# A change to a kernel

A Trainium2 kernel in raw Bass. Each change is traced through the code before it is run; then its result is given, and at the end why.

## The inputs

From the reference program:

~~~python
kernel_name = 'mk_conv_preact_d2_conv_nchw512_r4_0ec2b3'
~~~

The reference program's inputs, by name, type and shape:

~~~text
x: float32 [8, 128, 16, 16]
L0_conv_w_qkv: float32 [384, 128]
L0_conv_w_gate: float32 [4, 128]
L0_conv_b_gate: float32 [4]
L1_conv_W_qkv: float32 [128, 128]
L1_conv_b_qkv: float32 [128]
L1_conv_W_proj: float32 [128, 128]
L1_conv_b_proj: float32 [128]
~~~

## The kernel

This version passes the check below. Lines that stand in the diff are not repeated here, as marked.

~~~python
from contextlib import ExitStack
import concourse.bass as bass
from concourse import mybir
P = 128
B, H, W = 8, 16, 16
N = H * W
DIL = (1, 2, 4, 8)
ND = len(DIL)
CD = P // ND
HEADS = 2
HD = CD // HEADS
KK = 9
PHASES = 2
SLOTS = B // PHASES
QP = N // 4
QR = H // 4
GC = 4
H1 = 4
HD1 = P // H1
PAD = [d if d < 4 else 0 for d in DIL]
ROWS = [H + 2 * p for p in PAD]
EPS = 1e-5
SCALE0 = float(HD) ** -0.5
SCALE1 = float(N) ** -0.5
CENTRE_FIRST = (1, 0, 2)
# ... lines 26 to 36 stand in the diff
    return sorted((x for x in every if x not in taken), key=lambda x: (chain[x[0]] + START[x[1]], x[1]))
F32 = mybir.dt.float32
# ... lines 39 to 45 stand in the diff
    return max(0, -co), min(W, W - co), co
def pieces(s):
    d = DIL[s]
    if PAD[s]:
        return [(3, 0, 1, 0, 0, 0, d, H)]
    return [(1, 1, 0, 0, 0, 0, 0, H), (2, 0, 2, d, -d, 0, d, H - d)]
def row_offsets(s, j):
    if PAD[s]:
        return 0, 3
    return (0 if QR * j >= DIL[s] else 1), (3 if QR * j + DIL[s] < H else 2)
def additions(s):
    pairs = [(3 * ci + 1, 3 * ci + ri) for ci, ri in ((1, 0), (0, 0), (1, 2), (0, 2), (2, 0))]
    pairs += [(4, 1), (7, 8), (4, 7)]
    after = [None, None, 0, 1, None, 3, 4, 6]
# ... lines 60 to 66 stand in the diff
    ro = (ri - 1) * DIL[s]
    return max(0, -ro), min(H, H - ro)
def view(t, offset, dims):
    return bass.AP(t, offset, [[t[:].ap[0][0], P]] + [list(x) for x in dims if x[1] > 1])
def build(nc, x, wpack, consts, selc, out):
    with ExitStack() as ctx:
        def sb(name, shape):
            return ctx.enter_context(nc.sbuf_tensor(name, shape, F32))
        def sem(name):
            return ctx.enter_context(nc.semaphore(name))
        xt = sb("xt", [P, B, N])
        xn = sb("xn", [P, B, N])
        wp = sb("wp", [P, W_END])
        cs = sb("cs", [P, C_END])
        sel = sb("sel", [P, 4, ND, P])
        q = sb("q", [P, ND, PHASES, N])
        k = [sb(f"k{s}", [P, PHASES, ROWS[s], W]) for s in range(ND)]
        v = [sb(f"v{s}", [P, PHASES, ROWS[s], W]) for s in range(ND)]
        qk = [sb(f"qk{s}", [P, KK, N]) for s in range(ND)]
        pv = [sb(f"pv{s}", [P, KK, N]) for s in range(ND)]
        acc = sb("acc", [P, PHASES, ND, N])
        shifted = sb("shifted", [P, KK, QP])
        expd = sb("expd", [P, KK, QP])
        prob = sb("prob", [P, PHASES, KK, QP])
# ... lines 91 to 99 stand in the diff
        mhalf = sb("mhalf", [P, B])
        rstd = sb("rstd", [P, B])
        nbias = sb("nbias", [P, B])
        warm = sb("warm", [P, 1])
        pooled = sb("pooled", [P, B])
        pexp = sb("pexp", [P, PHASES, P])
        glog = sb("glog", [P, PHASES, ND])
        gsh = sb("gsh", [P, PHASES, ND])
        gex = sb("gex", [P, PHASES, ND])
        gpick = sb("gpick", [P, PHASES, ND])
        gmax = sb("gmax", [P, PHASES])
        gsum = sb("gsum", [P, PHASES])
        grec = sb("grec", [P, PHASES])
        gsel = sb("gsel", [P, PHASES])
        gate = sb("gate", [P, PHASES])
        x1 = sb("x1", [P, B, N])
        xn1 = sb("xn1", [P, GROUPS, GB, N])
        pT = sb("pT", [P, GROUPS, GB * 2, P])
        amax = sb("amax", [P, GROUPS, GB])
        ash = sb("ash", [P, GROUPS, GB, HD1])
        aex = sb("aex", [P, GROUPS, GB, HD1])
        asum = sb("asum", [P, GROUPS, GB])
        arec = sb("arec", [P, GROUPS, GB])
# ... lines 123 to 144 stand in the diff
        rstd_ready = sem("rstd_ready")
        xn_ready = sem("xn_ready")
        xn_act_ready = sem("xn_act_ready")
        pexp_ready = sem("pexp_ready")
        glog_ready = sem("glog_ready")
        gshift_ready = sem("gshift_ready")
        gexp_ready = sem("gexp_ready")
        proj_ready = sem("proj_ready")
        proj_copied = sem("proj_copied")
        qk_ready = sem("qk_ready")
        scores_ready = sem("scores_ready")
        shift_ready = sem("shift_ready")
        exp_ready = sem("exp_ready")
        prob_ready = sem("prob_ready")
        spread_ready = sem("spread_ready")
        pv_ready = sem("pv_ready")
# ... lines 161 to 167 stand in the diff
        att_ready = sem("att_ready")
        ashift_ready = sem("ashift_ready")
        aexp_ready = sem("aexp_ready")
# ... lines 171 to 178 stand in the diff
        ident = cs[:, C_ID:C_ID + P]
        def group(g):
            first = PHASES * GB * (g % 2) + g // 2
            return slice(first, first + PHASES * (GB - 1) + 1, PHASES)
        def batch(g, i):
            return group(g).start + PHASES * i
        tiles = [(kind, s) for s in range(ND) for kind in (0, 1)] + [(2, s) for s in range(ND)]
        def operands(ph, s, n, target, slot):
            ci, ri = divmod(slot, 3)
            c0, c1, _ = columns(DIL[s], ci)
            r0, r1 = valid_rows(s, ri)
            def rect(t):
                return t.rearrange("p (r c) -> p r c", c=W)[:, r0:r1, c0:c1]
            o = rect(acc[:, ph, s, :] if target == 4 else pv[s][:, target, :])
            a = rect(pv[s][:, 4, :]) if n == 0 and PAD[s] else o
            return o, a, rect(pv[s][:, slot, :])
        block = ctx.enter_context(nc.Block())
        @block.sync
        def _(sp):
# ... lines 198 to 203 stand in the diff
            for n in range(B):
                b = batch(n // GB, n % GB)
                sp.wait_ge(out_ready, n + 1)
                sp.dma_start(out[b], x1[:, b, :]).then_inc(out_stored, 16)
            sp.wait_ge(out_stored, 16 * B)
        @block.gpsimd
        def _(pool):
            nc.gpsimd.memset(mhalf[:], -0.5).then_inc(mhalf_set, 1)
            nc.gpsimd.memset(sel[:], 0.0).then_inc(sel_zeroed, 1)
            for s in range(ND):
                if PAD[s]:
                    for t in (k[s], v[s]):
                        for r in (0, PAD[s] + H):
                            last = nc.gpsimd.memset(t[:, :, r:r + PAD[s], :], 0.0)
            last.then_inc(halo_zeroed, 1)
            pool.wait_ge(var_ready, 1)
            pool.wait_ge(mhalf_set, 1)
            nc.gpsimd.tensor_tensor(rstd[:], gvar[:], mhalf[:], ALU.pow).then_inc(rstd_ready, 1)
            def rsqrt(g):
                pool.wait_ge(var_ready, g + 2)
                nc.gpsimd.tensor_tensor(rstd[:, group(g)], gvar[:, group(g)], mhalf[:, group(g)],
                                        ALU.pow).then_inc(rstd_ready, 1)
            base = 0
            for ph in range(PHASES):
                for s in range(POOL_SUMS[ph]):
                    for n, (target, slot, after) in enumerate(additions(s)):
                        chunk = 12 * ph + 3 * s + ADD_NEEDS[n]
                        if n == 0 or ADD_NEEDS[n] > ADD_NEEDS[n - 1]:
                            pool.wait_ge(pv_ready, chunk)
                        if after is not None:
                            pool.wait_ge(added, base + after + 1)
                        o, a, b = operands(ph, s, n, target, slot)
                        nc.gpsimd.tensor_tensor(o, a, b, ALU.add).then_inc(added, 1)
                        if ph == 1 and (s, n) in RSQRT_AFTER:
                            rsqrt(RSQRT_AFTER.index((s, n)))
                    base += ADDS
            for g in range(len(RSQRT_AFTER), GROUPS):
# ... lines 241 to 250 stand in the diff
                                     scale=rstd[:, b:b + 1]).then_inc(xn_act_ready, 1)
            act.wait_ge(halo_zeroed, 1)
            for n, (kind, s) in enumerate(tiles):
                act.wait_ge(proj_ready, n + 1)
                src = ps[:, PROJ_BANKS[n % len(PROJ_BANKS)], :]
                if kind == 0:
                    nc.scalar.copy(q[:, s, :, :], src.rearrange("p (h n) -> p h n", h=PHASES)).then_inc(proj_copied, 1)
# ... lines 258 to 288 stand in the diff
        def _(dve):
            settled = [0]
            def link(ins):
                settled[0] += 1
                ins.then_inc(dve_settled, 1)
                dve.wait_ge(dve_settled, settled[0])
            for s, d in enumerate(DIL):
                t = qk[s][:].rearrange("p (a i) (r c) -> p a (i r) c", i=3, c=W)
                nc.vector.memset(t[:, 0, :, 0:d], 0.0)
                last = nc.vector.memset(t[:, 2, :, W - d:W], 0.0)
            link(last)
            for s, d in enumerate(DIL):
                if not PAD[s]:
                    t = qk[s][:].rearrange("p (a i) n -> p a i n", i=3)
# ... lines 303 to 319 stand in the diff
                link(nc.vector.tensor_tensor(gsq[:, bs], gst[:, bs, 0], gst[:, bs, 0], ALU.mult))
                nc.vector.scalar_tensor_tensor(out=gvar[:, bs], in0=gst[:, bs, 1], scalar=EPS, in1=gsq[:, bs],
                                               op0=ALU.add, op1=ALU.subtract).then_inc(var_ready, 1)
            def norm_bias(bs, g):
                dve.wait_ge(rstd_ready, g + 1)
# ... lines 325 to 331 stand in the diff
            for b in range(B):
# ... lines 333 to 339 stand in the diff
                nc.vector.tensor_copy(dst, view(pooled, ph, [[0, P // (SLOTS * HEADS)], [PHASES, SLOTS], [0, HEADS]])
# ... lines 341 to 347 stand in the diff
                nc.vector.tensor_tensor(gsh[:], glog[:], view(gmax, 0, [[1, PHASES], [0, ND]]),
                                        ALU.subtract).then_inc(gshift_ready, 1)
            def gate_pick():
                dve.wait_ge(gexp_ready, 1)
                link(nc.vector.tensor_reduce(gsum[:], gex[:], AX.X, ALU.add))
                link(nc.vector.reciprocal(grec[:], gsum[:]))
                link(nc.vector.tensor_tensor(gpick[:], gex[:], view(cs, C_DIL, [[0, PHASES], [1, ND]]), ALU.mult))
                link(nc.vector.tensor_reduce(gsel[:], gpick[:], AX.X, ALU.add))
                link(nc.vector.tensor_tensor(gate[:], gsel[:], grec[:], ALU.mult))
            def multiply_qk(ph, s, ci):
                if ph == 0:
                    dve.wait_ge(proj_copied, 2 * s + 2)
                elif ci == 0:
                    dve.wait_ge(scores_ready, s + 1)
                c0, c1, co = columns(DIL[s], ci)
                for n, ri, dri, r0, dr, a0, da, rows in pieces(s):
                    o = view(qk[s], (3 * ci + ri) * N + r0 * W + c0, [[dri * N + dr * W, n], [W, rows], [1, c1 - c0]])
                    a = view(q, (s * PHASES + ph) * N + r0 * W + c0, [[dr * W, n], [W, rows], [1, c1 - c0]])
                    b = view(k[s], (ph * ROWS[s] + a0) * W + c0 + co, [[da * W, n], [W, rows], [1, c1 - c0]])
                    last = nc.vector.tensor_tensor(o, a, b, ALU.mult)
                if ci == 2:
# ... lines 369 to 378 stand in the diff
                link(nc.vector.tensor_reduce(ssum[:], view(expd, 0, [[1, QP], [QP, KK]]), AX.X, ALU.add))
                link(nc.vector.reciprocal(srec[:], ssum[:]))
                nc.vector.scalar_tensor_tensor(out=prob[:, ph, :, :], in0=expd[:], scalar=gate[:, ph:ph + 1],
                                               in1=view(srec, 0, [[0, KK], [1, QP]]), op0=ALU.mult, op1=ALU.mult
                                               ).then_inc(prob_ready, 1)
            def multiply_pv(ph, s, part):
                ci = CENTRE_FIRST[part]
                c = 12 * ph + 3 * s + part
                if c == 0:
                    dve.wait_ge(proj_copied, len(tiles))
                dve.wait_ge(spread_ready, c + 1)
                if ph and part == 0:
                    dve.wait_ge(added, ADDS * (s + 1))
                c0, c1, co = columns(DIL[s], ci)
                nc_ = c1 - c0
                for n, ri, dri, r0, dr, a0, da, rows in pieces(s):
                    o = view(pv[s], (3 * ci + ri) * N + r0 * W + c0, [[dri * N + dr * W, n], [W, rows], [1, nc_]])
                    if ci == 1 and n == 1:
                        o = view(acc, (ph * ND + s) * N, [[W, rows], [1, nc_]])
                    a = view(ps, 1024 * (c % 2) + 64 * r0 + W * ri + c0, [[W * dri + 64 * dr, n], [64, rows], [1, nc_]])
                    b = view(v[s], (ph * ROWS[s] + a0) * W + c0 + co, [[da * W, n], [W, rows], [1, nc_]])
                    last = nc.vector.tensor_tensor(o, a, b, ALU.mult)
                last.then_inc(pv_ready, 1)
            def add_neighbours(ph, s):
                done = ADDS * (s - POOL_SUMS[ph])
                for n, (target, slot, after) in enumerate(additions(s)):
                    if n == 0 or ADD_NEEDS[n] > ADD_NEEDS[n - 1]:
                        dve.wait_ge(pv_ready, 12 * ph + 3 * s + ADD_NEEDS[n])
                    if after is not None:
                        dve.wait_ge(dve_added, done + after + 1)
                    o, a, b = operands(ph, s, n, target, slot)
# ... lines 410 to 429 stand in the diff
            def attention_divide(g):
                dve.wait_ge(aexp_ready, g + 1)
                link(nc.vector.tensor_reduce(asum[:, g], aex[:, g], AX.X, ALU.add))
                link(nc.vector.reciprocal(arec[:, g], asum[:, g]))
                link(nc.vector.tensor_tensor(anorm[:, g], aex[:, g], view(arec, GB * g, [[1, GB], [0, HD1]]), ALU.mult))
                nc.vector.tensor_tensor(ablk[:, g].rearrange("p i (h e) -> p i h e", h=H1),
                                        view(anorm, GB * HD1 * g, [[HD1, GB], [0, H1], [1, HD1]]),
# ... lines 437 to 452 stand in the diff
                    multiply_qk(0, s, ci)
            gate_shift()
            for ci in range(3):
                multiply_qk(1, 0, ci)
            gate_pick()
            softmax_shift(0)
            multiply_qk(1, 1, 0)
            softmax_divide(0)
            multiply_qk(1, 1, 1)
            multiply_qk(1, 1, 2)
            for c in range(12):
# ... lines 464 to 470 stand in the diff
            for c in range(12):
                multiply_pv(1, c // 3, c % 3)
                if c % 3 == 2 and c // 3 >= POOL_SUMS[1]:
                    add_neighbours(1, c // 3)
                for step, g in DVE_BETWEEN.get(c, ()):
                    steps[step](g)
            for step, g in order(DVE_CHAIN, DVE_BETWEEN):
                steps[step](g)
        @block.tensor
# ... lines 480 to 488 stand in the diff
                if n >= len(PROJ_BANKS):
                    pe.wait_ge(proj_copied, n - len(PROJ_BANKS) + 1)
                w0 = W_QKV + P * kind + CD * s
                for j in range(SLOTS):
                    if n == 0:
                        done = [b for b in range(2 * j + 2) if b in NORM_ON_ACT]
                        if done:
                            pe.wait_ge(xn_act_ready, len(done))
                        pe.wait_ge(xn_ready, 2 * j + 2 - len(done))
                    last = mm(ps[32 * j:32 * j + 32, bank, :], wp[:, w0:w0 + CD],
                              xn[:, 2 * j:2 * j + 2, :].rearrange("p h n -> p (h n)"))
                last.then_inc(proj_ready, 1)
            def gate_logits():
                pe.wait_ge(pexp_ready, PHASES)
                pe.wait_ge(var_ready, 1)
                for ph in range(PHASES):
                    last = mm(ps[:, ST, 32 + ND * ph:32 + ND * ph + ND], pexp[:, ph, :], wp[:, W_GATE:W_GATE + ND])
# ... lines 506 to 515 stand in the diff
                last.then_inc(scores_ready, 1)
            def spread(ph, s):
                if s == 0:
                    pe.wait_ge(prob_ready, ph + 1)
                    pe.wait_ge(proj_copied, len(tiles))
                for part, ci in enumerate(CENTRE_FIRST):
                    c = 12 * ph + 3 * s + part
                    if c >= 2:
                        pe.wait_ge(pv_ready, c - 1)
                    c0, c1, _ = columns(DIL[s], ci)
                    for j in range(4):
                        i0, i1 = row_offsets(s, j)
                        dims = lambda slot, row: [[slot, i1 - i0], [row, QR], [1, c1 - c0]]
                        o = view(ps, 1024 * (c % 2) + 64 * QR * j + W * i0 + c0, dims(W, 64))
                        m = view(prob, (ph * KK + 3 * ci + i0) * QP + c0, dims(QP, W))
                        last = mm(o, sel[:, j, s, :], m)
                    last.then_inc(spread_ready, 1)
            def restore(g):
                ph, first = g // 2, GB * (g % 2)
                if g % 2 == 0:
                    pe.wait_ge(added, ADDS * sum(POOL_SUMS[:ph + 1]))
                    if POOL_SUMS[ph] < ND:
                        pe.wait_ge(dve_added, ADDS * (ND - POOL_SUMS[ph]))
                if g == 0:
                    pe.wait_ge(shift_ready, PHASES)
                if g == 2:
                    pe.wait_ge(pv_ready, 12 * PHASES)
                for i in range(GB):
                    for s in range(ND):
                        last = mm(ps[32 * s:32 * s + 32, FIRST_BANK[g], N * i:N * i + N],
# ... lines 546 to 562 stand in the diff
                for i in range(GB):
# ... lines 564 to 604 stand in the diff
                for step, g in PE_BETWEEN.get(s, ()):
                    steps[step](g)
            for step, g in order(PE_CHAIN, PE_BETWEEN):
                steps[step](g)
def kernel(**inputs):
    import numpy as np
    import concourse.bacc as bacc
# ... lines 612 to 622 stand in the diff
    reduce_ = np.zeros((P, ND, 32), np.float32)
# ... lines 624 to 630 stand in the diff
    for s in range(ND):
        selc[:, s, :] = score[:, None] == 8 * s + head_of
    arrays = {"x_dram": np.ascontiguousarray(get("x").reshape(B, P, N)),
              "wpack_dram": np.ascontiguousarray(wpack), "consts_dram": np.ascontiguousarray(consts),
              "selc_dram": selc}
    nc = bacc.Bacc("TRN2", target_bir_lowering=False, num_devices=1)
    args = [nc.dram_tensor(n, a.shape, mybir.dt.from_np(a.dtype), kind="ExternalInput").ap() for n, a in arrays.items()]
    out = nc.dram_tensor("out_dram", (B, P, N), F32, kind="ExternalOutput").ap()
    build(nc, *args, out)
    r = run_bass_kernel_spmd(nc, [arrays], core_ids=[0])
    return r.results[0]["out_dram"].reshape(B, P, H, W)
~~~

## The check

Each version is built for the chip and then run in the instruction-level simulator with its race detector on. The run must end, and the outputs must be finite and agree with the reference within bounds. A version can fail by a data race, a semaphore race, a deadlock, NaN or inf, wrong values, a read of memory that it has not written, or a refusal by the build. The simulator fills memory that was never written with NaN and refuses most reads of bytes that still belong to an earlier tile.

## Change 1, to the kernel above

~~~diff
--- before.py
+++ after.py
@@ -26,11 +26,11 @@
 GB = 2
 GROUPS = B // GB
 NORM_ON_ACT = (1, 3, 5)
-DVE_BETWEEN = {8: ((0, 0),), 9: ((0, 1),), 10: ((1, 0),), 11: ((1, 1), (2, 0))}
-PE_BETWEEN = {2: ((0, 0), (0, 1)), 3: ((1, 0), (1, 1))}
-RSQRT_AFTER = ((1, 4), (1, 7))
-PE_CHAIN, DVE_CHAIN, ACT_CHAIN = (0, 2, 7, 9, 13, 15, 17), (1, 3, 5, 8, 10, 12, 18), (6, 11, 14, 16)
-START = (0, 2, 5, 8)
+DVE_BETWEEN = {2: ((0, 0),), 4: ((0, 1),), 6: ((1, 0),), 7: ((2, 0),), 8: ((1, 1),), 10: ((2, 1),)}
+PE_BETWEEN = {0: ((0, 0),), 1: ((0, 1), (1, 0)), 2: ((1, 1), (2, 0)), 3: ((2, 1),)}
+RSQRT_AFTER = ((1, 3), (2, 0))
+PE_CHAIN, DVE_CHAIN, ACT_CHAIN = (0, 3, 8, 10, 12, 16, 18), (1, 4, 6, 13, 15, 19), (2, 7, 9, 11, 14, 17)
+START = (0, 2, 11, 14)
 def order(chain, between=()):
     every = [(step, g) for step in range(len(chain)) for g in range(GROUPS)]
     taken = [x for xs in dict(between).values() for x in xs]
@@ -39,7 +39,7 @@
 ALU = mybir.AluOpType
 ACT = mybir.ActivationFunctionType
 AX = mybir.AxisListType
-W_QKV, W_GATE, W_1, W_1T, W_PT, W_B1, W_BP, W_B1R, W_BG, W_END = 0, 384, 388, 516, 644, 772, 773, 774, 902, 906
+W_QKV, W_GATE, W_1T, W_PT, W_B1, W_BP, W_BG, W_END = 0, 384, 388, 516, 644, 645, 646, 650
 C_ID, C_GRP, C_RED, C_BLK, C_DIL, C_END = 0, 128, 256, 384, 512, 516
 def columns(d, ci):
     co = (ci - 1) * d
@@ -60,7 +60,7 @@
     return [(t, a, f) for (t, a), f in zip(pairs, after)]
 ADDS = len(additions(0))
 ADD_NEEDS = (1, 2, 2, 2, 3, 3, 3, 3)
-POOL_SUMS = (ND, 2)
+POOL_SUMS = (ND, 3)
 def valid_rows(s, ri):
     if PAD[s]:
         return 0, H
@@ -91,9 +91,8 @@
         smax = sb("smax", [P, QP])
         ssum = sb("ssum", [P, QP])
         srec = sb("srec", [P, QP])
-        bst = sb("bst", [P, B, 6])
-        mv = sb("mv", [P, B, 2])
-        msq = sb("msq", [P, B])
+        sums = sb("sums", [P, B, 2])
+        sums1 = sb("sums1", [P, B, 2])
         gst = sb("gst", [P, B, 2])
         gsq = sb("gsq", [P, B])
         gvar = sb("gvar", [P, B])
@@ -123,22 +122,24 @@
         anorm = sb("anorm", [P, GROUPS, GB, HD1])
         ablk = sb("ablk", [P, GROUPS, GB, P])
         mT = sb("mT", [P, GROUPS, GB, P])
-        mwT = sb("mwT", [P, GROUPS, GB, P])
-        obias = sb("obias", [P, GROUPS, GB])
+        p1 = sb("p1", [P, GROUPS, GB, N])
         ps = ctx.enter_context(nc.psum_tensor("ps", [P, 8, 512], F32))
-        SC = 4
+        SC = (4, 6)
         ST = 7
         PROJ_BANKS = (0, 1, 2, 3, 6)
+        IDLE_BANK = 5
         FIRST_BANK, SECOND_BANK = (4, 6, 0, 2), (5, 7, 1, 3)
         x_loaded = [sem(f"x_loaded{i}") for i in range(4)]
         w_loaded = sem("w_loaded")
         c_loaded = sem("c_loaded")
+        grp_loaded = sem("grp_loaded")
         sel_zeroed = sem("sel_zeroed")
         sel_loaded = sem("sel_loaded")
         halo_zeroed = sem("halo_zeroed")
         dve_settled = sem("dve_settled")
         mhalf_set = sem("mhalf_set")
-        stats_ready = sem("stats_ready")
+        sum_ready = sem("sum_ready")
+        square_ready = sem("square_ready")
         gstats_ready = sem("gstats_ready")
         nbias_ready = sem("nbias_ready")
         var_ready = sem("var_ready")
@@ -161,7 +162,6 @@
         added = sem("added")
         dve_added = sem("dve_added")
         restored = sem("restored")
-        obias_ready = sem("obias_ready")
         xn1_ready = sem("xn1_ready")
         pT_ready = sem("pT_ready")
         pT_copied = sem("pT_copied")
@@ -171,8 +171,8 @@
         ablk_ready = sem("ablk_ready")
         mT_ready = sem("mT_ready")
         mT_copied = sem("mT_copied")
-        mwT_ready = sem("mwT_ready")
-        mwT_copied = sem("mwT_copied")
+        p1_ready = sem("p1_ready")
+        p1_copied = sem("p1_copied")
         fin_ready = sem("fin_ready")
         out_ready = sem("out_ready")
         out_stored = sem("out_stored")
@@ -198,6 +198,7 @@
             xv = x.rearrange("b c n -> c b n")
             for i in range(4):
                 sp.dma_start(xt[:, 2 * i:2 * i + 2, :], xv[:, 2 * i:2 * i + 2, :]).then_inc(x_loaded[i], 16)
+            sp.dma_start(wp[:], wpack).then_inc(w_loaded, 16)
             sp.wait_ge(sel_zeroed, 1)
             for j in range(4):
                 sp.dma_start(sel[32 * j:32 * j + 32, j, :, :], selc).then_inc(sel_loaded, 16)
@@ -241,10 +242,16 @@
                 rsqrt(g)
         @block.scalar
         def _(act):
-            act.dma_start(wp[:], wpack).then_inc(w_loaded, 16)
-            act.dma_start(cs[:], consts).then_inc(c_loaded, 16)
+            act.dma_start(cs[:, C_GRP:C_GRP + P], consts[:, C_GRP:C_GRP + P]).then_inc(grp_loaded, 16)
             act.wait_ge(mhalf_set, 1)
             nc.scalar.activation(warm[:], mhalf[:, 0:1], ACT.Exp)
+            for b in range(B):
+                if b % 2 == 0:
+                    act.wait_ge(x_loaded[b // 2], 16)
+                nc.scalar.activation(xn1[:, b // GB, b % GB, :], xt[:, b, :], ACT.Square,
+                                     accum_out=sums[:, b, 1:2]).then_inc(square_ready, 1)
+            act.dma_start(cs[:, C_ID:C_ID + P], consts[:, C_ID:C_ID + P]).then_inc(c_loaded, 16)
+            act.dma_start(cs[:, C_RED:C_END], consts[:, C_RED:C_END]).then_inc(c_loaded, 16)
             act.wait_ge(nbias_ready, 1)
             for b in NORM_ON_ACT:
                 nc.scalar.activation(xn[:, b, :], xt[:, b, :], ACT.Identity, bias=nbias[:, b:b + 1],
@@ -258,31 +265,41 @@
                 else:
                     dst = (k, v)[kind - 1][s][:, :, PAD[s]:PAD[s] + H, :]
                     nc.scalar.copy(dst, src.rearrange("p (h r c) -> p h r c", h=PHASES, c=W)).then_inc(proj_copied, 1)
-            act.wait_ge(gshift_ready, 1)
-            nc.scalar.activation(gex[:], gsh[:], ACT.Exp).then_inc(gexp_ready, 1)
+                if n == 9:
+                    act.wait_ge(gshift_ready, 1)
+                    nc.scalar.activation(gex[:], gsh[:], ACT.Exp).then_inc(gexp_ready, 1)
             for ph in range(PHASES):
                 act.wait_ge(shift_ready, ph + 1)
                 if ph:
                     act.wait_ge(prob_ready, ph)
                 nc.scalar.activation(expd[:], shifted[:], ACT.Exp, scale=SCALE0).then_inc(exp_ready, 1)
+            def squares(g):
+                for i in range(GB):
+                    b = batch(g, i)
+                    act.wait_ge(sum_ready, B + GB * g + i + 1)
+                    nc.scalar.activation(pT[:, g, 2 * i:2 * i + 2, :].rearrange("p t n -> p (t n)"), x1[:, b, :],
+                                         ACT.Square, accum_out=sums1[:, b, 1:2]).then_inc(square_ready, 1)
             def norm(g):
                 act.wait_ge(nbias_ready, g + 2)
                 for i in range(GB):
                     b = batch(g, i)
                     nc.scalar.activation(xn1[:, g, i, :], x1[:, b, :], ACT.Identity, bias=nbias[:, b:b + 1],
                                          scale=rstd[:, b:b + 1]).then_inc(xn1_ready, 1)
+            def copy_projection(g):
+                act.wait_ge(p1_ready, g + 1)
+                nc.scalar.activation(p1[:, g].rearrange("p i n -> p (i n)"), ps[:, FIRST_BANK[g], :], ACT.Identity,
+                                     bias=wp[:, W_B1:W_B1 + 1]).then_inc(p1_copied, 1)
+            def copy_pT(g):
+                act.wait_ge(pT_ready, g + 1)
+                nc.scalar.copy(pT[:, g].rearrange("p a n -> p (a n)"), ps[:, SECOND_BANK[g], :]).then_inc(pT_copied, 1)
             def attention_exp(g):
                 act.wait_ge(ashift_ready, g + 1)
                 nc.scalar.activation(aex[:, g], ash[:, g], ACT.Exp, scale=SCALE1).then_inc(aexp_ready, 1)
             def copy_fused(g):
                 act.wait_ge(mT_ready, g + 1)
-                nc.scalar.copy(mT[:, g], ps[:, FIRST_BANK[g], 0:GB * P].rearrange("p (i n) -> p i n", i=GB)
+                nc.scalar.copy(mT[:, g], ps[:, SECOND_BANK[g], 0:GB * P].rearrange("p (i n) -> p i n", i=GB)
                                ).then_inc(mT_copied, 1)
-            def copy_fused_projection(g):
-                act.wait_ge(mwT_ready, g + 1)
-                nc.scalar.copy(mwT[:, g], ps[:, SECOND_BANK[g], 0:GB * P].rearrange("p (i n) -> p i n", i=GB)
-                               ).then_inc(mwT_copied, 1)
-            steps = (norm, attention_exp, copy_fused, copy_fused_projection)
+            steps = (squares, norm, copy_projection, copy_pT, attention_exp, copy_fused)
             for step, g in order(ACT_CHAIN):
                 steps[step](g)
         @block.vector
@@ -303,17 +320,6 @@
                     nc.vector.memset(t[:, :, 0, 0:d * W], 0.0)
                     last = nc.vector.memset(t[:, :, 2, (H - d) * W:N], 0.0)
             link(last)
-            def channel_stats(src, bs):
-                for b in range(B)[bs]:
-                    if src is xt and b % 2 == 0:
-                        dve.wait_ge(x_loaded[b // 2], 16)
-                    last = nc.vector.bn_stats(bst[:, b, :], src[:, b, :])
-                link(last)
-                for b in range(B)[bs]:
-                    last = nc.vector.bn_aggr(mv[:, b, :], bst[:, b, :])
-                link(last)
-                link(nc.vector.tensor_tensor(msq[:, bs], mv[:, bs, 0], mv[:, bs, 0], ALU.mult))
-                nc.vector.tensor_tensor(mv[:, bs, 1], mv[:, bs, 1], msq[:, bs], ALU.add).then_inc(stats_ready, 1)
             def group_variance(bs, n, bank, g):
                 dve.wait_ge(gstats_ready, g + 1)
                 link(nc.vector.tensor_copy(gst[:, bs, :], ps[:, bank, 0:2 * n].rearrange("p (b t) -> p b t", t=2)))
@@ -325,7 +331,10 @@
                 nc.vector.scalar_tensor_tensor(out=nbias[:, bs], in0=gst[:, bs, 0], scalar=-1.0, in1=rstd[:, bs],
                                                op0=ALU.mult, op1=ALU.mult).then_inc(nbias_ready, 1)
             every = slice(0, B)
-            channel_stats(xt, every)
+            for b in range(B):
+                if b % 2 == 0:
+                    dve.wait_ge(x_loaded[b // 2], 16)
+                nc.vector.tensor_reduce(sums[:, b, 0:1], xt[:, b, :], AX.X, ALU.add).then_inc(sum_ready, 1)
             group_variance(every, B, ST, 0)
             norm_bias(every, 0)
             dve.wait_ge(nbias_ready, 1)
@@ -333,7 +342,8 @@
                 if b not in NORM_ON_ACT:
                     nc.vector.tensor_scalar(xn[:, b, :], xt[:, b, :], rstd[:, b:b + 1], nbias[:, b:b + 1],
                                             ALU.mult, ALU.add).then_inc(xn_ready, 1)
-            link(nc.vector.tensor_tensor(pooled[:], mv[:, :, 0], rstd[:], ALU.mult))
+            link(nc.vector.scalar_tensor_tensor(out=pooled[:], in0=sums[:, :, 0], scalar=1.0 / N, in1=rstd[:],
+                                                op0=ALU.mult, op1=ALU.mult))
             link(nc.vector.tensor_tensor(pooled[:], pooled[:], nbias[:], ALU.add))
             for ph in range(PHASES):
                 dst = pexp[:, ph, :].rearrange("p (i j h) -> p i j h", j=SLOTS, h=HEADS)
@@ -341,7 +351,6 @@
                                       ).then_inc(pexp_ready, 1)
             def gate_shift():
                 dve.wait_ge(glog_ready, 1)
-                bg = wp[:, W_BG:W_BG + ND]
                 link(nc.vector.tensor_tensor(glog[:], ps[:, ST, 32:32 + PHASES * ND].rearrange("p (h s) -> p h s", s=ND),
                                              view(wp, W_BG, [[0, PHASES], [1, ND]]), ALU.add))
                 link(nc.vector.tensor_reduce(gmax[:], glog[:], AX.X, ALU.max))
@@ -369,10 +378,10 @@
                     last.then_inc(qk_ready, 1)
             def softmax_shift(ph):
                 dve.wait_ge(scores_ready, ND * (ph + 1))
-                link(nc.vector.tensor_reduce(smax[:], view(ps, 512 * SC, [[1, QP], [QP, KK]]), AX.X, ALU.max))
+                link(nc.vector.tensor_reduce(smax[:], view(ps, 512 * SC[ph], [[1, QP], [QP, KK]]), AX.X, ALU.max))
                 if ph:
                     dve.wait_ge(exp_ready, ph)
-                nc.vector.tensor_tensor(shifted[:], view(ps, 512 * SC, [[QP, KK], [1, QP]]),
+                nc.vector.tensor_tensor(shifted[:], view(ps, 512 * SC[ph], [[QP, KK], [1, QP]]),
                                         view(smax, 0, [[0, KK], [1, QP]]), ALU.subtract).then_inc(shift_ready, 1)
             def softmax_divide(ph):
                 dve.wait_ge(exp_ready, ph + 1)
@@ -410,20 +419,18 @@
                     nc.vector.tensor_tensor(o, a, b, ALU.add).then_inc(dve_added, 1)
             def first_residual(g):
                 dve.wait_ge(restored, g + 1)
-                link(nc.vector.tensor_tensor(x1[:, group(g), :], xt[:, group(g), :],
-                                             ps[:, FIRST_BANK[g], :].rearrange("p (i n) -> p i n", i=GB), ALU.add))
-                channel_stats(x1, group(g))
+                for i in range(GB):
+                    b = batch(g, i)
+                    nc.vector.scalar_tensor_tensor(out=x1[:, b, :], in0=ps[:, FIRST_BANK[g], N * i:N * i + N], scalar=1.0,
+                                                   in1=xt[:, b, :], op0=ALU.mult, op1=ALU.add,
+                                                   accum_out=sums1[:, b, 0:1]).then_inc(sum_ready, 1)
             def second_variance(g):
                 group_variance(group(g), GB, SECOND_BANK[g], g + 1)
             def second_norm_bias(g):
                 norm_bias(group(g), g + 1)
-            def copy_pT(g):
-                dve.wait_ge(pT_ready, g + 1)
-                nc.vector.tensor_tensor(pT[:, g], ps[:, FIRST_BANK[g], :].rearrange("p (a n) -> p a n", n=P),
-                                        view(wp, W_B1R, [[0, 2 * GB], [1, P]]), ALU.add).then_inc(pT_copied, 1)
             def attention_shift(g):
                 dve.wait_ge(att_ready, g + 1)
-                att = ps[:, SECOND_BANK[g], 0:GB * HD1].rearrange("p (i e) -> p i e", e=HD1)
+                att = ps[:, FIRST_BANK[g], 0:GB * HD1].rearrange("p (i e) -> p i e", e=HD1)
                 link(nc.vector.tensor_reduce(amax[:, g], att, AX.X, ALU.max))
                 nc.vector.tensor_tensor(ash[:, g], att, view(amax, GB * g, [[1, GB], [0, HD1]]),
                                         ALU.subtract).then_inc(ashift_ready, 1)
@@ -437,16 +444,13 @@
                                         view(cs, C_BLK, [[0, GB], [HD1, H1], [1, HD1]]),
                                         ALU.mult).then_inc(ablk_ready, 1)
             def second_residual(g):
-                dve.wait_ge(mwT_ready, g + 1)
-                link(nc.vector.tensor_scalar(obias[:, g], ps[:, FIRST_BANK[g], GB * P:GB * P + GB],
-                                             wp[:, W_BP:W_BP + 1], None, ALU.add))
                 dve.wait_ge(fin_ready, g + 1)
                 for i in range(GB):
                     b = batch(g, i)
-                    nc.vector.scalar_tensor_tensor(out=x1[:, b, :], in0=ps[:, SECOND_BANK[g], N * i:N * i + N],
-                                                   scalar=obias[:, g, i:i + 1], in1=x1[:, b, :], op0=ALU.add,
+                    nc.vector.scalar_tensor_tensor(out=x1[:, b, :], in0=ps[:, FIRST_BANK[g], N * i:N * i + N],
+                                                   scalar=wp[:, W_BP:W_BP + 1], in1=x1[:, b, :], op0=ALU.add,
                                                    op1=ALU.add).then_inc(out_ready, 1)
-            steps = (first_residual, second_variance, second_norm_bias, copy_pT, attention_shift, attention_divide,
+            steps = (first_residual, second_variance, second_norm_bias, attention_shift, attention_divide,
                      second_residual)
             for s in range(ND):
                 for ci in range(3):
@@ -464,7 +468,7 @@
                 multiply_pv(0, c // 3, c % 3)
                 if c < 6:
                     multiply_qk(1, 2 + c // 3, c % 3)
-                if c == 7:
+                if c == 8:
                     softmax_shift(1)
                 if c == 9:
                     softmax_divide(1)
@@ -480,9 +484,17 @@
         def _(pe):
             def mm(o, w, m, start=True, stop=True):
                 return nc.tensor.matmul(o, w, m, start=start, stop=stop)
-            pe.wait_ge(c_loaded, 16)
-            pe.wait_ge(stats_ready, 1)
-            mm(ps[:, ST, 0:2 * B], cs[:, C_GRP:C_GRP + P], mv[:].rearrange("p b t -> p (b t)")).then_inc(gstats_ready, 1)
+            def keep_clock(n):
+                for _ in range(n):
+                    mm(ps[:, IDLE_BANK, 0:N], xt[:, 0, 0:P], xt[:, 0, :])
+            pe.wait_ge(x_loaded[0], 16)
+            keep_clock(3)
+            pe.wait_ge(grp_loaded, 16)
+            pe.wait_ge(sum_ready, B)
+            pe.wait_ge(square_ready, B)
+            mm(ps[:, ST, 0:2 * B], cs[:, C_GRP:C_GRP + P], sums[:].rearrange("p b t -> p (b t)")).then_inc(gstats_ready, 1)
+            keep_clock(4)
+            pe.wait_ge(w_loaded, 16)
             def project(n):
                 kind, s = tiles[n]
                 bank = PROJ_BANKS[n % len(PROJ_BANKS)]
@@ -506,10 +518,13 @@
                 last.then_inc(glog_ready, 1)
             def sum_scores(ph, s):
                 if s == 0 and ph:
-                    pe.wait_ge(shift_ready, ph)
+                    pe.wait_ge(proj_copied, 10)
+                    pe.wait_ge(gshift_ready, 1)
+                if s == 0 and ph == 0:
+                    pe.wait_ge(c_loaded, 32)
                 pe.wait_ge(qk_ready, ND * ph + s + 1)
                 w = cs[:, C_RED + 32 * s:C_RED + 32 * s + 32]
-                for a, b, bank in ((0, 8, SC), (8, 9, SC + 1)):
+                for a, b, bank in ((0, 8, SC[ph]), (8, 9, SC[ph] + 1)):
                     for j in range(4):
                         last = mm(ps[32 * j:32 * j + 32, bank, 0:(b - a) * QP].rearrange("p (o n) -> p o n", n=QP), w,
                                   qk[s][:, a:b, QP * j:QP * j + QP], start=(s == 0), stop=(s == ND - 1))
@@ -546,17 +561,21 @@
                                   ident[:, 32 * (first + i):32 * (first + i) + 32], acc[:, ph, s, :])
                 last.then_inc(restored, 1)
             def group_stats(g):
-                pe.wait_ge(stats_ready, g + 2)
-                if g == 1:
-                    pe.wait_ge(gexp_ready, 1)
+                pe.wait_ge(sum_ready, B + GB * (g + 1))
+                pe.wait_ge(square_ready, B + GB * (g + 1))
                 mm(ps[:, SECOND_BANK[g], 0:2 * GB].rearrange("p (i t) -> p i t", t=2), cs[:, C_GRP:C_GRP + P],
-                   mv[:, group(g), :]).then_inc(gstats_ready, 1)
-            def project_tokens(g):
-                for i in range(GB):
-                    pe.wait_ge(xn1_ready, GB * g + i + 1)
+                   sums1[:, group(g), :]).then_inc(gstats_ready, 1)
+            def project_second(g):
+                pe.wait_ge(xn1_ready, GB * (g + 1))
+                mm(ps[:, FIRST_BANK[g], :], wp[:, W_1T:W_1T + P], xn1[:, g].rearrange("p i n -> p (i n)")
+                   ).then_inc(p1_ready, 1)
+            def transpose(g):
+                pe.wait_ge(p1_copied, g + 1)
+                pe.wait_ge(var_ready, g + 2)
+                for i in range(GB):
                     for t in range(2):
-                        last = mm(ps[:, FIRST_BANK[g], N * i + P * t:N * i + P * t + P],
-                                  xn1[:, g, i, P * t:P * t + P], wp[:, W_1T:W_1T + P])
+                        last = nc.tensor.transpose(ps[:, SECOND_BANK[g], N * i + P * t:N * i + P * t + P],
+                                                   p1[:, g, i, P * t:P * t + P], ident)
                 last.then_inc(pT_ready, 1)
             def attention(g):
                 pe.wait_ge(pT_copied, g + 1)
@@ -564,41 +583,39 @@
                     for t in range(2):
                         for h in range(H1):
                             w = pT[:, g, 2 * i + t, HD1 * h:HD1 * h + HD1]
-                            last = mm(ps[32 * h:32 * h + 32, SECOND_BANK[g], HD1 * i:HD1 * i + HD1], w, w,
+                            last = mm(ps[32 * h:32 * h + 32, FIRST_BANK[g], HD1 * i:HD1 * i + HD1], w, w,
                                       start=(t == 0), stop=(t == 1))
                 last.then_inc(att_ready, 1)
             def fuse(g):
                 pe.wait_ge(ablk_ready, g + 1)
                 for i in range(GB):
-                    last = mm(ps[:, FIRST_BANK[g], P * i:P * i + P], ablk[:, g, i, :], wp[:, W_PT:W_PT + P])
+                    last = mm(ps[:, SECOND_BANK[g], P * i:P * i + P], ablk[:, g, i, :], wp[:, W_PT:W_PT + P])
                 last.then_inc(mT_ready, 1)
-            def fuse_projection(g):
+            def finish(g):
                 pe.wait_ge(mT_copied, g + 1)
                 for i in range(GB):
-                    mm(ps[:, SECOND_BANK[g], P * i:P * i + P], wp[:, W_1:W_1 + P], mT[:, g, i, :])
-                for i in range(GB):
-                    last = mm(ps[:, FIRST_BANK[g], GB * P + i:GB * P + i + 1], mT[:, g, i, :], wp[:, W_B1:W_B1 + 1])
-                last.then_inc(mwT_ready, 1)
-            def finish(g):
-                pe.wait_ge(mwT_copied, g + 1)
-                for i in range(GB):
-                    last = mm(ps[:, SECOND_BANK[g], N * i:N * i + N], mwT[:, g, i, :], xn1[:, g, i, :])
+                    last = mm(ps[:, FIRST_BANK[g], N * i:N * i + N], mT[:, g, i, :], p1[:, g, i, :])
                 last.then_inc(fin_ready, 1)
-            steps = (restore, group_stats, project_tokens, attention, fuse, fuse_projection, finish)
+            steps = (restore, group_stats, project_second, transpose, attention, fuse, finish)
             for n in range(8):
                 project(n)
             gate_logits()
-            for s in range(ND):
-                sum_scores(0, s)
-                project(8 + s)
+            sum_scores(0, 0)
+            project(8)
+            sum_scores(0, 1)
+            project(9)
+            sum_scores(0, 2)
+            sum_scores(0, 3)
+            project(10)
+            project(11)
             sum_scores(1, 0)
             pe.wait_ge(sel_loaded, 64)
             spread(0, 0)
             sum_scores(1, 1)
             spread(0, 1)
             sum_scores(1, 2)
+            spread(0, 2)
             sum_scores(1, 3)
-            spread(0, 2)
             spread(0, 3)
             for s in range(ND):
                 spread(1, s)
@@ -612,11 +629,10 @@
     from concourse.bass_utils import run_bass_kernel_spmd
     def get(name):
         return np.asarray(inputs[name])
-    w1, b1 = get("L1_conv_W_qkv"), get("L1_conv_b_qkv")
     wpack = np.concatenate([
-        get("L0_conv_w_qkv").T, get("L0_conv_w_gate").T, w1, w1.T, get("L1_conv_W_proj").T, b1[:, None],
-        get("L1_conv_b_proj")[:, None], np.broadcast_to(b1, (P, P)), np.broadcast_to(get("L0_conv_b_gate"), (P, ND))],
-        axis=1)
+        get("L0_conv_w_qkv").T, get("L0_conv_w_gate").T, get("L1_conv_W_qkv").T, get("L1_conv_W_proj").T,
+        get("L1_conv_b_qkv")[:, None], get("L1_conv_b_proj")[:, None],
+        np.broadcast_to(get("L0_conv_b_gate"), (P, ND))], axis=1)
     p = np.arange(P)
     score = np.arange(32)
     head_of = 2 * (p // CD) + p % CD // HD
@@ -624,7 +640,7 @@
     for s in range(ND):
         reduce_[p, s, 8 * s + head_of] = 1
     consts = np.concatenate([
-        np.eye(P, dtype=np.float32), (p[:, None] // GC == p // GC).astype(np.float32) / GC, reduce_.reshape(P, -1),
+        np.eye(P, dtype=np.float32), (p[:, None] // GC == p // GC).astype(np.float32) / (GC * N), reduce_.reshape(P, -1),
         (p[:, None] // HD1 == p // HD1).astype(np.float32),
         (p[:, None] % 32 // 8 == np.arange(ND)).astype(np.float32)], axis=1)
     selc = np.zeros((32, ND, P), np.float32)
~~~

### Trace

1. Hunks in order. Schedule tables, RSQRT_AFTER, chains and START are renumbered. wpack loses W_1 and the broadcast b1. POOL_SUMS becomes (4, 3). `bst/mv/msq` give way to `sums`, `sums1`; `mwT/obias` to `p1`. SC becomes (4, 6), IDLE_BANK is 5. Semaphores grp_loaded, sum_ready, square_ready, p1_ready and p1_copied replace stats_ready, obias_ready and the mwT pair. wp moves to the sync queue, cs splits into three DMAs. ScalarE gains squares, copy_projection and copy_pT, and its gate Exp moves inside the tile loop. VectorE loses channel_stats. TensorE gains keep_clock, project_second, transpose, and a new score order. The host arrays follow.

2. Are constants read before they land? PE waits grp_loaded 16 before C_GRP, w_loaded 16 before `project`, and c_loaded 32 in `sum_scores(0, 0)`. Two DMAs of 16 share c_loaded, but 32 is the total, so no partial count satisfies it. VectorE reads C_DIL in gate_pick after `multiply_qk(1, 0, 0)` waited on scores_ready 1, which follows c_loaded 32. W_BG is read after glog_ready, behind w_loaded. W_B1 and W_BP come behind p1_ready and fin_ready. Covered.

3. wpack layout: 384 + 4 + 128 + 128 + 1 + 1 + 4 = 650, equal to W_END, with the array order matching the offsets.

4. First statistics. VectorE raises sum_ready to 8 and ScalarE raises square_ready to 8; PE waits for both before reading `sums`. Columns 0 and 1 have one writer each. The matrix is divided by GC*N = 1024, so gst holds mean and E[x²], as group_variance expects. `pooled` reads sums on VectorE with no direct link, but gstats_ready, awaited in group_variance, follows PE's sum_ready 8. The scalar 1/N restores the mean.

5. Scratch outputs. Square writes all of xn1, and later pT[:, g]. Norm overwrites xn1 after nbias_ready, which descends from square_ready. copy_pT waits pT_ready; transpose waited var_ready g+2, descending from square_ready 8 + 2(g+1). Both overwrites are ordered through completions, not queue order.

6. Projection and score banks. Tiles 0 to 11 use 0,1,2,3,6,0,1,2,3,6,0,1. `sum_scores(1, 0)` writes banks 6 and 7. Tile 9 is the last on 6, and `proj_copied, 10` covers its copy. The gate logits leave bank 7 before gshift_ready 1, also awaited. Phase 0 uses 4 and 5; keep_clock wrote 5 earlier from the same engine, whose matmuls complete in order, and no engine reads that junk before `start=(s == 0)` overwrites it.

7. Can the front deadlock? ScalarE stops after tile 9 for gshift_ready. VectorE's gate_shift needs proj_copied 8 (already met) and glog_ready from PE after project(7). PE reaches project(9) needing proj_copied 5. `sum_scores(1, 0)` needs proj_copied 10, raised before that stop. Clear.

8. Middle of phase 0. spread c=8 waits pv_ready 7; then `sum_scores(1, 3)` waits qk_ready 8, raised at VectorE c=5. VectorE at c=8 runs multiply_pv, then softmax_shift(1) on scores_ready 8, which PE posts without another pv. softmax_divide(1) at c=9 needs exp_ready 2; ScalarE needs shift_ready 2 and prob_ready 1. No cycle.

9. Phase 1 interleave. After VectorE c=2, first_residual(0) needs restored 1: PE restore(0) follows spread(1,0), whose last wait is pv_ready 13. After c=4 it needs restored 2: spread c=17 waits pv_ready 16, and VectorE has posted 17. group_stats(0) needs sum_ready 10 and square_ready 10, both available. At c=6 second_variance(0) takes gstats_ready 2. Pool's rsqrt after (1, 3) needs pv 17 and var_ready 2. At c=7 norm_bias takes rstd_ready 2; at c=8 group_stats(1) is needed, which precedes project_second(0). The latter needs norm(0), fed at c=7. At c=10 rsqrt after (2, 0) needs pv 19 and var_ready 3 from c=8. It moves.

10. Tail orders. PE: T0, R2, A0, T1, A1, GS2, R3, F0, GS3, Fin0, F1, P2, Fin1, T2, P3, A2, T3, A3, F2, Fin2, F3, Fin3. VectorE: FR2, AS0, AD0, AS1, SV2, FR3, AD1, SNB2, SV3, SR0, SNB3, SR1, AS2, AD2, AS3, AD3, SR2, SR3. ScalarE: sq0, sq1, norm0, cp0, norm1, pT0, cp1, pT1, sq2, exp0, exp1, sq3, fused0, norm2, fused1, cp2, norm3, pT2, cp3, exp2, pT3, fused2, exp3, fused3. Suspect: pT1 precedes sq2, while GS2 needs sq2; T1 precedes GS2 and R2 precedes T1, so both are fed. sq3 needs FR3, after R3, which PE passes before F0. P3 needs norm3, which needs SNB3, which follows SV3 on GS3. exp3 follows fused2, which needs F2, and F2 waits for AD2 behind A3, fed by pT3 ahead of fused2. Every wait finds its producer earlier, and every counter rises in group order 0 to 3.

11. Reused banks, g=0: restore writes 4, first_residual reads it; project_second follows xn1_ready, after both sum_ready counts. ScalarE reads 4 before p1_copied, which precedes attention. attention's reader finishes before ablk, hence before finish. Bank 5: stats, transpose after var_ready 2, fuse after ablk, itself after pT_copied. Groups 2 and 3 use banks 0 to 3; restore(2) waits pv_ready 24. restore(1) takes bank 6, freed by shift_ready 2. The skill page on PSUM says different engines must be kept apart by bank and quadrant; these waits do that.

12. Sums on Pool: restore(2) waits 8 × 7 = 56 and dve_added 8; VectorE adds only s=3 with done = 0. Matches.

13. Algebra: p1 = w1·xn1 + b1, its transpose is the former biased pT, and mTᵀ·p1 + bp equals the old fused form with obias. The transpose is fp32 into PSUM, 128×128. project_second streams 512 columns, one bank, the matmul limit.

14. Operands: first_residual reads one PSUM and one SBUF tensor, within VectorE's limit. Its accum_out, with 1.0·ps + xt and op1 add, is taken as a row sum of the output; the argument's handling lies outside the printed code. ScalarE's accumulator output is named in the Trainium skill's activation tables page as an fp32 sum along the free dim.

15. Space: the large tensors total about 190 KiB (qk and pv 36 each, k and v 9.75 each, p1 8), under the roughly 208 KiB the SBUF page gives.

16. No fault was followed to a failure. The riskiest access is the phase 1 score write into banks 6 and 7, closed by `pe.wait_ge(proj_copied, 10)` with `pe.wait_ge(gshift_ready, 1)`. Residual doubt lies in the accum_out semantics. The forecast is a pass.

Verdict before the run: it passes the check (chance of passing: 86 in 100).

### Result

The version passed the check.

## Why change 1 passed

A near version deadlocked:

~~~text
DeadlockException: Deadlock detected!
simulate(): machine quiescent with 35 timeline(s) still parked — deadlock:
  core 0 I-211: parked on SemWait { wait: SyncWait { sync_type: semaphore, id: 116, ant_name: Some("var_ready"), wait_mode: sem_ge_imm, wait_value: Some(4), wait_reg: None }, receive_overhead_ns: 35 }
  core 0 I-281: parked on SemWait { wait: SyncWait { sync_type: semaphore, id: 112, ant_name: Some("sum_ready"), wait_mode: sem_ge_imm, wait_value: Some(13), wait_reg: None }, receive_overhead_ns: 8 }
[cut]
~~~

From that version to this one:

~~~diff
--- before.py
+++ after.py
@@ -31,5 +31,5 @@
 RSQRT_AFTER = ((1, 3), (2, 0))
 PE_CHAIN, DVE_CHAIN, ACT_CHAIN = (0, 3, 8, 10, 12, 16, 18), (1, 4, 6, 13, 15, 19), (2, 7, 9, 11, 14, 17)
-START = (0, 2, 5, 8)
+START = (0, 2, 11, 14)
 def order(chain, between=()):
     every = [(step, g) for step in range(len(chain)) for g in range(GROUPS)]
~~~

The riskiest place is where groups 0 and 1 hand over to groups 2 and 3, because ScalarE and TensorE each sort their steps by `chain[x[0]] + START[x[1]]`. `PE_BETWEEN` puts `project_second(1)` after the last spread, ahead of `restore(2)`. It waits `xn1_ready` 4, which `norm(1)` raises.

With `START = (0, 2, 11, 14)`, ScalarE's `squares(2)` has key 2 + 11 = 13 and `norm(1)` has 7 + 2 = 9, so `norm(1)` runs first. TensorE passes, `restore(2)` runs, `first_residual(2)` raises `sum_ready` to 13, and `squares(2)` proceeds.

With `(0, 2, 5, 8)`, `squares(2)` has key 7 and precedes `norm(1)`. It needs `sum_ready` 8 + 4 + 0 + 1 = 13, the value on which I-281 is parked. That increment comes from `first_residual(2)`, which waits `restored` 3 from `restore(2)`, queued behind `project_second(1)`. This closes the cycle.

I-211, at `var_ready` 4, is likely Pool's `rsqrt(2)`, a victim. TensorE's own wait is cut from the message and follows from the code. The deciding rule, that each engine's waits block the steps issued after them, comes from the code's order and the message.

The trace in hindsight. The forecast was right. Step 10 decided it: the three tail orders recompute exactly, and ScalarE's list has norm1 ahead of sq2. One figure is false: step 15 gives k and v 9.75 KiB each, but `PAD` is 1, 2, 0, 0, so `ROWS` sums to 70 and each set takes 2 × 70 × 16 × 4 = 8960 bytes, or 8.75 KiB; the total is about 188 KiB and still fits. The proof is thin at the deciding place, though. On TensorE, step 9 goes no further than `project_second(0)`, and step 10 tests sq2 against GS2, sq3 and P3, but never `project_second(1)` against norm1 and `restore(2)`. "Every wait finds its producer earlier" covers that pair only in general words. Step 16 names a bank reuse as the riskiest access, while the near version broke on step order. Step 14 took `accum_out` on trust, as its handling is not printed; the pass settles in the simulator that the sum is right, and nothing about the chip.

To carry over. When a change retunes per-engine step orders from sort keys, write out each engine's full sequence, including steps pinned in the between tables, and check that no engine queues a later group's wait, where the increment it needs comes from a step queued behind an earlier pinned wait or one that waits for such a step, ahead of a step that this pinned wait needs.
